# A change to a kernel

A Trainium2 kernel in Tile for eight cores. Each change is traced through the code before it is run; then its result is given, and at the end why.

## The inputs

From the reference program:

~~~python
kernel_name = 'mk_adaln_d1_jaxref_r8_900f2b'
~~~

The reference program's inputs, by name, type and shape, before any split over the cores:

~~~text
L0_attn_x: bfloat16 [8, 512, 128]
L0_attn_W_in: bfloat16 [384, 128]
L0_attn_W_zxbcdt: bfloat16 [772, 128]
L0_attn_conv_w: bfloat16 [512, 4]
L0_attn_conv_b: bfloat16 [512]
L0_attn_dt_bias: bfloat16 [4]
L0_attn_A_log: bfloat16 [4]
L0_attn_D_param: bfloat16 [4]
L0_attn_norm_pre_w: bfloat16 [128]
L0_attn_norm_gated_w: bfloat16 [256]
L0_attn_W_out: bfloat16 [128, 256]
L0_ffn_w_router: bfloat16 [128, 8]
L0_ffn_w1: bfloat16 [8, 128, 512]
L0_ffn_b1: bfloat16 [8, 512]
L0_ffn_w2: bfloat16 [8, 512, 128]
L0_ffn_b2: bfloat16 [8, 128]
L0_c: bfloat16 [8, 128]
L0_wmod: bfloat16 [128, 768]
~~~

## The kernel

This version passes the check below.

~~~python
import numpy as np
import ml_dtypes
import concourse.bass as bass
from concourse import mybir
from concourse.replica_groups import get_cc_xor_peer_info
F32 = mybir.dt.float32
BF16 = mybir.dt.bfloat16
ACT = mybir.ActivationFunctionType
ALU = mybir.AluOpType
AX = mybir.AxisListType
ET = mybir.EngineType
P = 128
T = 512
NT = 4
H = 4
NE = 8
EPS = 1e-5
LN_EXP = "natural_log_exp_and_others"
def input_shard_spec():
    core = ("core_a", "core_b", "hbm")
    return {"L0_attn_x": (core, None, None), "L0_c": (core, None)}
def _constants():
    ident = np.eye(P, dtype=np.float32)
    rot = np.zeros((P, P), np.float32)
    for o in range(P):
        rot[o ^ 4, o] = 1.0
    upper = np.triu(np.ones((P, P), np.float32))
    lower = np.tril(np.ones((P, P), np.float32), -1)
    mask = -32768.0 * lower
    consts = np.concatenate([ident, rot, upper, -upper, lower, mask], axis=1)
    inv = 1.0 / 10000.0 ** (np.arange(0, 8, 2, dtype=np.float32) / 8)
    freqs = np.arange(T, dtype=np.float32)[None, :] * inv[:, None]
    d = np.arange(P)
    cos = np.cos(freqs)[d % 4]
    sin = np.sin(freqs)[d % 4] * np.where((d % 8) < 4, -1.0, 1.0)[:, None]
    rope = np.concatenate([cos, sin], axis=1)
    return consts.astype(ml_dtypes.bfloat16), rope.astype(ml_dtypes.bfloat16)
def bc(ap, shape):
    return ap.to_broadcast(shape)
def kernel(tc, ins, outs):
    nc = tc.nc
    out = outs[0]
    consts_np, rope_np = _constants()
    consts_d = nc.inline_tensor(consts_np)
    rope_d = nc.inline_tensor(rope_np)
    V, S, G, PE, SP = nc.vector, nc.scalar, nc.gpsimd, nc.tensor, nc.sync
    A = lambda name: ins[name][:]
    with (
        tc.sbuf_pool(name="sb", bufs=1) as sb,
        tc.sbuf_pool(name="work", bufs=3) as wk,
        tc.psum_pool(name="ps", bufs=5) as ps,
        tc.psum_pool(name="pso", bufs=3) as pso,
        tc.manual_schedule(engines={ET.Activation, ET.DVE, ET.PE, ET.Pool, ET.SP}),
    ):
        def bank(dtype=F32, width=512, parts=P):
            return ps.tile([parts, width], dtype, tag="bank", name="bank")
        def obank(dtype=F32, width=512, parts=P):
            return pso.tile([parts, width], dtype, tag="obank", name="obank")
        def sbt(shape, dtype, name):
            return sb.tile(shape, dtype, name=name)
        x_sb = sbt([P, NT, P], BF16, "x_sb")
        cst = sbt([P, 6 * P], BF16, "cst")
        c_sb = sbt([P, 1], BF16, "c_sb")
        wmod = sbt([P, 6, P], BF16, "wmod")
        wq = sbt([P, P], BF16, "wq")
        rope = sbt([P, 2, T], BF16, "rope")
        wzx = sbt([P, 6, P], BF16, "wzx")
        wdt = sbt([H, P], BF16, "wdt")
        cw4 = sbt([4, T], BF16, "cw4")
        rows = sbt([6, P], BF16, "rows")
        npw = sbt([1, P], BF16, "npw")
        row1 = sbt([1, 12], BF16, "row1")
        wout = sbt([P, 2, P], BF16, "wout")
        w1 = sbt([P, NE, 512], BF16, "w1")
        w2 = sbt([P, NE, 4, P], BF16, "w2")
        b1 = sbt([NE, 512], BF16, "b1")
        b2 = sbt([NE, P], BF16, "b2")
        wr = sbt([P, NE], BF16, "wr")
        S.dma_start(out=cst[:], in_=consts_d[:])
        with nc.allow_non_contiguous_dma(reason="one column"):
            S.dma_start(out=c_sb[:], in_=A("L0_c").rearrange("o d -> d o"))
        SP.dma_start(out=x_sb[:].rearrange("p (a k) d -> p a k d", a=2), in_=A("L0_attn_x")[0].rearrange("(a p k) d -> p a k d", a=2, k=2))
        SP.dma_start(out=wmod[:], in_=A("L0_wmod").rearrange("k (m d) -> k m d", m=6))
        G.dma_start(out=wq[:], in_=A("L0_attn_W_in")[0:P, :])
        G.dma_start(out=cw4[:], in_=A("L0_attn_conv_w").rearrange("(j p) k -> j (p k)", j=4))
        SP.dma_start(out=npw[:], in_=A("L0_attn_norm_pre_w").unsqueeze(0))
        SP.dma_start(out=wzx[:], in_=A("L0_attn_W_zxbcdt")[0:768, :].rearrange("(j p) d -> p j d", p=P))
        SP.dma_start(out=wdt[:], in_=A("L0_attn_W_zxbcdt")[768:772, :])
        SP.dma_start(out=rope[:], in_=rope_d[:].rearrange("p (a t) -> p a t", a=2))
        G.dma_start(out=row1[:, 0:4], in_=A("L0_attn_dt_bias").unsqueeze(0))
        G.dma_start(out=row1[:, 4:8], in_=A("L0_attn_A_log").unsqueeze(0))
        G.dma_start(out=row1[:, 8:12], in_=A("L0_attn_D_param").unsqueeze(0))
        SP.dma_start(out=rows[0:2, :], in_=A("L0_attn_norm_gated_w").rearrange("(j p) -> j p", p=P))
        SP.dma_start(out=rows[2:6, :], in_=A("L0_attn_conv_b").rearrange("(j p) -> j p", p=P))
        SP.dma_start(out=wout[:], in_=A("L0_attn_W_out").rearrange("o (j f) -> o j f", j=2))
        SP.dma_start(out=wr[:], in_=A("L0_ffn_w_router"))
        SP.dma_start(out=b1[:], in_=A("L0_ffn_b1"))
        SP.dma_start(out=b2[:], in_=A("L0_ffn_b2"))
        for g in range(2):
            sl = slice(4 * g, 4 * g + 4)
            SP.dma_start(out=w2[:, sl], in_=A("L0_ffn_w2")[sl].rearrange("e (p c) d -> p e c d", p=P))
            SP.dma_start(out=w1[:, sl], in_=A("L0_ffn_w1")[sl].rearrange("e d h -> d e h"))
        ident, rot = cst[:, 0:P], cst[:, P:2 * P]
        upper, nupper, lower = cst[:, 2 * P:3 * P], cst[:, 3 * P:4 * P], cst[:, 4 * P:5 * P]
        mask = cst[:, 5 * P:6 * P]
        S.preload_act_table_set(LN_EXP)
        ones = sbt([P, P], BF16, "ones")
        V.memset(ones[:], 1.0)
        eps_t = sbt([P, 1], F32, "eps_t")
        V.memset(eps_t[:], EPS)
        one_t = sbt([P, 1], F32, "one_t")
        V.memset(one_t[:], 1.0)
        hp = sbt([P, 4 + T], BF16, "hp")
        G.memset(hp[:, 0:4], 0.0)
        eio = sbt([P, NE], F32, "eio")
        G.iota(eio[:], [[1, NE]], base=0, channel_multiplier=0, allow_small_or_imprecise_dtypes=True)
        def warm(n):
            w_ps = bank()
            for _ in range(n):
                PE.matmul(w_ps[:], ones[:], bc(ones[:, 0:1], [P, T]), start=True, stop=True)
        warm(6)
        st1 = sbt([P, NT, 6], F32, "st1")
        mv1 = sbt([P, NT, 2], F32, "mv1")
        sg = sbt([P, 1], F32, "sg")
        sc = sbt([P, 1], BF16, "sc")
        S.activation(sg[:], c_sb[:], ACT.Exp, scale=-1.0)
        V.bn_stats(st1[:, 0, :], x_sb[:, 0, :])
        V.bn_stats(st1[:, 1, :], x_sb[:, 1, :])
        V.bn_stats(st1[:, 2, :], x_sb[:, 2, :])
        V.tensor_scalar_add(sg[:], sg[:], 1.0)
        V.bn_stats(st1[:, 3, :], x_sb[:, 3, :])
        V.reciprocal(sg[:], sg[:])
        for t in range(NT):
            V.bn_aggr(mv1[:, t, :], st1[:, t, :])
        V.tensor_mul(sc[:], sg[:], c_sb[:])
        rs1 = sbt([P, NT, 1], F32, "rs1")
        S.activation(rs1[:], mv1[:, :, 1:2], ACT.Ln, bias=eps_t[:])
        S.activation(rs1[:], rs1[:], ACT.Exp, scale=-0.5)
        mod_ps = obank()
        for m in range(6):
            PE.matmul(mod_ps[:, m:m + 1], wmod[:, m, :], sc[:], start=True, stop=True)
        PE.matmul(mod_ps[:, P:2 * P], bc(sc[:], [P, P]), wmod[:, 5, :], start=True, stop=True)
        wqT_ps = bank()
        PE.matmul(wqT_ps[:, 0:2 * P], wq[:], cst[:, 0:2 * P], start=True, stop=True)
        cw_ps = obank()
        for k in range(4):
            PE.matmul(cw_ps[:, 4 * k:4 * k + 4], cw4[:, k::4], ident[0:4, 0:4], start=True, stop=True)
        wqT = sbt([P, 2, P], BF16, "wqT")
        S.activation(wqT[:].rearrange("p a d -> p (a d)"), wqT_ps[:, 0:2 * P], ACT.Copy)
        convf = sbt([P, 4, 4], F32, "convf")
        dtap = sbt([P, 4, 4, P], BF16, "dtap")
        wcT = sbt([P, 4, 4, P], BF16, "wcT")
        xn = sbt([P, NT, P], BF16, "xn")
        mod = sbt([P, 6], F32, "mod")
        scale1 = sbt([P, 2], F32, "scale1")
        hT = sbt([P, T], BF16, "hT")
        hT4 = hT[:].rearrange("d (a p k) -> d a k p", a=2, k=2)
        xnTs = [bank(BF16), bank(BF16)]
        for t in range(NT):
            V.tensor_scalar(xn[:, t, :], x_sb[:, t, :], mv1[:, t, 0:1], rs1[:, t, :], op0=ALU.subtract, op1=ALU.mult)
            PE.transpose(xnTs[t // 2][:, (t % 2) * P:(t % 2 + 1) * P], xn[:, t, :], ident)
            if t == 0:
                V.tensor_copy(mod[:], mod_ps[:, 0:6])
                V.tensor_copy(convf[:].rearrange("p k j -> p (k j)"), cw_ps[:, 0:16])
            if t == 1:
                V.tensor_scalar_add(scale1[:], mod[:, 1:5:3], 1.0)
        S.activation(hT4[:, 0], xnTs[0][:, 0:2 * P].rearrange("d (k p) -> d k p", k=2), ACT.Identity, scale=scale1[:, 0:1], bias=mod[:, 0:1])
        V.tensor_scalar(hT4[:, 1], xnTs[1][:, 0:2 * P].rearrange("d (k p) -> d k p", k=2), scale1[:, 0:1], mod[:, 0:1], op0=ALU.mult, op1=ALU.add)
        for j in (2, 3, 0, 1):
            G.tensor_tensor(dtap[:, j], bc(ident.unsqueeze(1), [P, 4, P]), bc(convf[:, :, j].unsqueeze(2), [P, 4, P]), op=ALU.mult)
        npw_ps = bank()
        PE.matmul(npw_ps[:, 0:1], npw[:], ones[0:1, 0:1], start=True, stop=True)
        npf = sbt([P, 1], F32, "npf")
        S.activation(npf[:], npw_ps[:, 0:1], ACT.Copy)
        wzT_ps = bank()
        for j in range(2):
            PE.matmul(wzT_ps[:, j * P:(j + 1) * P], wzx[:, j, :], ident, start=True, stop=True)
        PE.matmul(wzT_ps[:, 2 * P:2 * P + H], wdt[:], ident[0:H, 0:H], start=True, stop=True)
        wzT = sbt([P, 2 * P + H], BF16, "wzT")
        S.activation(wzT[:], wzT_ps[:, 0:2 * P + H], ACT.Copy, scale=npf[:])
        q2_ps = bank()
        PE.matmul(q2_ps[:], wqT[:, 1, :], hT[:], start=True, stop=True)
        q_ps = bank()
        PE.matmul(q_ps[:], wqT[:, 0, :], hT[:], start=True, stop=True)
        def tap_weights(j, on_act):
            pst = bank()
            PE.matmul(pst[:], wzx[:, 2 + j, :], dtap[:, j].rearrange("p k d -> p (k d)"), start=True, stop=True)
            dst = wcT[:, j].rearrange("p k d -> p (k d)")
            if on_act:
                S.activation(dst, pst[:], ACT.Copy, scale=npf[:])
            else:
                V.tensor_scalar_mul(dst, pst[:], npf[:])
        qq = sbt([P, T], BF16, "qq")
        S.activation(qq[:], q2_ps[:], ACT.Square)
        ra = sbt([P, T], BF16, "ra")
        rb = sbt([P, T], BF16, "rb")
        qT = sbt([P, T], BF16, "qT")
        V.tensor_mul(ra[:], q_ps[:], rope[:, 0, :])
        V.tensor_mul(rb[:], q2_ps[:], rope[:, 1, :])
        dt_ps = obank()
        rt = sbt([P, NT], F32, "rt")
        rtb = sbt([P, NT], BF16, "rtb")
        warm(1)
        for t in range(NT):
            PE.matmul(dt_ps[:, 16 + t:17 + t], qq[:, t * P:(t + 1) * P], ones[:, 0:1], start=True, stop=True)
        S.activation(rt[:], dt_ps[:, 16:20], ACT.Ln, bias=eps_t[:], scale=1.0 / P)
        S.activation(rtb[:], rt[:], ACT.Exp, scale=-0.5)
        tap_weights(2, True)
        prm_ps = obank()
        PE.matmul(prm_ps[:, 0:6], rows[:], ident[0:6, 0:6], start=True, stop=True)
        PE.matmul(prm_ps[:, 6:14], ones[0:1, :], row1[:, 0:8], start=True, stop=True)
        for q in range(2):
            PE.matmul(prm_ps[64 * q:64 * q + 64, 14:16], ones[0:1, 0:64], row1[:, 8 + q:12:2], start=True, stop=True)
        prf = sbt([P, 16], F32, "prf")
        S.activation(prf[:], prm_ps[:, 0:16], ACT.Copy)
        negA = sbt([P, H], F32, "negA")
        S.activation(negA[:], prf[:, 10:14], ACT.Exp)
        rq_ps = bank()
        for t in range(NT):
            PE.matmul(rq_ps[:, t * P:(t + 1) * P], bc(rtb[:, t:t + 1], [P, P]), ident, start=True, stop=True)
        for t in range(NT):
            for i, r in enumerate((ra, rb)):
                PE.matmul(dt_ps[:, t * H:(t + 1) * H], r[:, t * P:(t + 1) * P], wzT[:, 2 * P:2 * P + H], start=(i == 0), stop=(i == 1))
        tap_weights(3, True)
        warm(3)
        V.tensor_add(qT[:], ra[:], rb[:])
        dtr = sbt([P, NT, H], F32, "dtr")
        V.tensor_tensor(dtr[:], dt_ps[:, 0:16].rearrange("p (t h) -> p t h", h=H), bc(rtb[:].unsqueeze(2), [P, NT, H]), op=ALU.mult)
        V.tensor_tensor(dtr[:], dtr[:], bc(prf[:, 6:10].unsqueeze(1), [P, NT, H]), op=ALU.add)
        nab = sbt([P, NT, H], F32, "nab")
        V.scalar_tensor_tensor(nab[:], dtr[:], -1.0, dtr[:], op0=ALU.mult, op1=ALU.min)
        u = sbt([P, NT, H], F32, "u")
        S.activation(u[:], nab[:], ACT.Exp)
        l1p = sbt([P, NT, H], F32, "l1p")
        S.activation(l1p[:], u[:], ACT.Ln, bias=one_t[:])
        S.preload_act_table_set("silu_and_others")
        V.tensor_mul(hp[:, 4:], qT[:], rq_ps[:])
        tap_weights(0, False)
        tap_weights(1, False)
        lo_b = sbt([P, NT, H], F32, "lo_b")
        V.scalar_tensor_tensor(lo_b[:], u[:], -0.5, u[:], op0=ALU.mult, op1=ALU.mult)
        V.tensor_add(lo_b[:], lo_b[:], u[:])
        V.tensor_tensor(l1p[:], l1p[:], lo_b[:], op=ALU.max)
        V.tensor_tensor(l1p[:], l1p[:], u[:], op=ALU.min)
        dt = sbt([P, NT, H], F32, "dt")
        V.scalar_tensor_tensor(dt[:], dtr[:], 0.0, l1p[:], op0=ALU.max, op1=ALU.add)
        adt = sbt([P, NT, H], F32, "adt")
        V.scalar_tensor_tensor(adt[:], dt[:], -1.0, bc(negA[:].unsqueeze(1), [P, NT, H]), op0=ALU.mult, op1=ALU.mult)
        ah = sbt([P, NT, H], BF16, "ah")
        V.tensor_scalar_max(ah[:], adt[:], -120.0)
        gbr = sbt([P, P], F32, "gbr")
        S.activation(gbr[:], mod_ps[:, P:2 * P], ACT.Copy)
        def floored(dst, src, shape, name):
            sign = sbt(shape, F32, name + "_sign")
            pos = sbt(shape, F32, name + "_pos")
            neg = sbt(shape, F32, name + "_neg")
            G.tensor_scalar(sign[:], src, 0.0, None, op0=ALU.is_ge)
            G.tensor_scalar_max(pos[:], src, 0.25)
            G.tensor_scalar_min(neg[:], src, -0.25)
            G.tensor_tensor(pos[:], pos[:], neg[:], op=ALU.subtract)
            G.tensor_tensor(pos[:], pos[:], sign[:], op=ALU.mult)
            G.tensor_tensor(dst, pos[:], neg[:], op=ALU.add)
        gate = sbt([P, 1], F32, "gate")
        gbb = sbt([P, P], BF16, "gbb")
        dga = sbt([P, P], BF16, "dga")
        dD = sbt([P, 2, P], BF16, "dD")
        floored(gate[:], mod[:, 2:3], [P, 1], "ga")
        G.tensor_scalar_mul(dga[:], ident, gate[:])
        for j in range(2):
            G.tensor_scalar_mul(dD[:, j, :], ident, prf[:, 14 + j:15 + j])
        floored(gbb[:], gbr[:], [P, P], "gb")
        xbc = sbt([P, 4, T], BF16, "xbc")
        gz = sbt([P, 2, T], BF16, "gz")
        gd = sbt([P, NT, P], BF16, "gd")
        go = sbt([P, 6, P], BF16, "go")
        BT, CT = xbc[:, 2, :], xbc[:, 3, :]
        off0 = (0, 3, 5)
        def conv(j):
            cps = bank()
            for k in range(4):
                PE.matmul(cps[:], wcT[:, j, k, :], hp[:, 1 + k:1 + k + T], start=(k == 0), stop=(k == 3))
            S.activation(xbc[:, j, :], cps[:], ACT.Silu, bias=prf[:, 2 + j:3 + j])
        def zproj(j):
            zps = bank()
            PE.matmul(zps[:], wzT[:, j * P:(j + 1) * P], hp[:, 4:], start=True, stop=True)
            S.activation(gz[:, j, :], zps[:], ACT.Silu)
        def cb(c):
            g_ps = bank()
            PE.matmul(g_ps[:, 0:T - c * P], BT[:, c * P:(c + 1) * P], CT[:, c * P:], start=True, stop=True)
            V.tensor_copy(gd[:, c, :], g_ps[:, 0:P])
            if c < 3:
                V.tensor_copy(go[:, off0[c]:off0[c] + 3 - c, :], g_ps[:, P:T - c * P].rearrange("p (a l) -> p a l", l=P))
        for j in (2, 3, 0, 1):
            conv(j)
        woT_ps = bank()
        for j in range(2):
            PE.matmul(woT_ps[:, j * P:(j + 1) * P], wout[:, j, :], dga[:], start=True, stop=True)
        woT = sbt([P, 2, P], BF16, "woT")
        for j in range(2):
            V.tensor_scalar_mul(woT[:, j, :], woT_ps[:, j * P:(j + 1) * P], prf[:, j:j + 1])
        def tile_cols(t):
            a, k = divmod(t, 2)
            return slice(256 * a + k, 256 * a + 256, 2)
        xr_ps = bank()
        for t in range(NT):
            PE.matmul(xr_ps[:, t * P:(t + 1) * P], qT[:, tile_cols(t)], dga[:], start=True, stop=True)
        xr = sbt([P, NT, P], F32, "xr")
        V.tensor_add(xr[:].rearrange("p t d -> p (t d)"), xr_ps[:], x_sb[:].rearrange("p t d -> p (t d)"))
        zproj(0)
        cb(0)
        cb(1)
        zproj(1)
        cb(2)
        cb(3)
        S.preload_act_table_set(LN_EXP)
        pr_ps = obank()
        first = True
        def pair(dst, w, c0, n):
            nonlocal first
            PE.matmul(pr_ps[:, dst * H:(dst + n) * H], w, ah[:, c0:c0 + n, :].rearrange("p c h -> p (c h)"), start=first, stop=False, skip_group_check=True)
            first = False
        pair(0, lower, 0, 3)
        pair(3, lower, 0, 2)
        pair(3, ones[:], 1, 2)
        pair(5, lower, 0, 1)
        pair(5, ones[:], 1, 1)
        pair(5, ones[:], 2, 1)
        slot = {(0, 1): 0, (1, 2): 1, (2, 3): 2, (0, 2): 3, (1, 3): 4, (0, 3): 5}
        wp = sbt([P, 6, H], F32, "wp")
        S.activation(wp[:].rearrange("p a h -> p (a h)"), pr_ps[:, 0:24], ACT.Exp)
        E = sbt([P, NT, H, P], BF16, "E")
        M = sbt([P, NT, H, P], BF16, "M")
        def decay(c):
            d_ps = bank()
            d3 = d_ps[:].rearrange("p (h l) -> p h l", h=H)
            PE.matmul(d3, ident, bc(mask.unsqueeze(1), [P, H, P]), start=True, stop=False, skip_group_check=True)
            PE.matmul(d3, nupper, bc(ah[:, c, :].unsqueeze(2), [P, H, P]), start=False, stop=False, skip_group_check=True)
            for h in range(H):
                PE.matmul(d3[:, h, :], bc(ah[:, c, h:h + 1], [P, P]), upper, start=False, stop=(h == H - 1), skip_group_check=True)
            S.activation(E[:, c].rearrange("p h l -> p (h l)"), d_ps[:], ACT.Exp)
        def mask_cb(c):
            V.tensor_tensor(M[:, c], E[:, c], bc(gd[:, c, :].unsqueeze(1), [P, H, P]), op=ALU.mult)
        dl = [sbt([P, 2, P], BF16, "dl0"), sbt([P, 2, 2 * P], BF16, "dl1")]
        zs = ((1,), (2, 3))
        def decay_in(a):
            dl_ps = obank()
            n = len(zs[a])
            for j in range(2):
                for i, z in enumerate(zs[a]):
                    for q in range(2):
                        PE.matmul(dl_ps[64 * q:64 * q + 64, (j * n + i) * P:(j * n + i + 1) * P], bc(ah[:, z, 2 * j + q:2 * j + q + 1], [P, 64]), upper, start=True, stop=True)
            S.activation(dl[a][:].rearrange("p j l -> p (j l)"), dl_ps[:, 0:2 * n * P], ACT.Exp)
        xt = sbt([P, NT, H, 64], BF16, "xt")
        xd = sbt([P, NT, H, 64], BF16, "xd")
        xw = sbt([P, 6, H, 64], BF16, "xw")
        def transposed(a):
            xt_ps = pso.tile([P, 2, 2, P], BF16, tag="obank", name="xt_ps")
            for j in range(2):
                for k in range(2):
                    PE.transpose(xt_ps[:, k, j, :], xbc[:, j, (2 * a + k) * P:(2 * a + k + 1) * P], ident)
            V.tensor_copy(xt[:, 2 * a:2 * a + 2].rearrange("p c h e -> p (c h e)"), xt_ps[:].rearrange("p c j e -> p (c j e)"))
            G.tensor_tensor(xd[:, 2 * a:2 * a + 2].rearrange("p c h e -> p (c h) e"), xt[:, 2 * a:2 * a + 2].rearrange("p c h e -> p (c h) e"), bc(dt[:, 2 * a:2 * a + 2].rearrange("p c h -> p (c h)").unsqueeze(2), [P, 2 * H, 64]), op=ALU.mult)
        def scaled(eng, a, c, n):
            eng.tensor_tensor(xw[:, a:a + n].rearrange("p c h e -> p (c h) e"), xt[:, c:c + n].rearrange("p c h e -> p (c h) e"), bc(wp[:, a:a + n].rearrange("p c h -> p (c h)").unsqueeze(2), [P, n * H, 64]), op=ALU.mult)
        transposed(0)
        transposed(1)
        V.tensor_mul(wp[:, 0:3], wp[:, 0:3], dt[:, 0:3])
        V.tensor_mul(wp[:, 3:5], wp[:, 3:5], dt[:, 0:2])
        V.tensor_mul(wp[:, 5:6], wp[:, 5:6], dt[:, 0:1])
        scaled(V, 0, 0, 1)
        scaled(G, 3, 0, 2)
        scaled(G, 5, 0, 1)
        scaled(G, 1, 1, 2)
        decay(0)
        decay(1)
        decay_in(0)
        mask_cb(0)
        mask_cb(1)
        decay(2)
        decay(3)
        decay_in(1)
        w2g = sbt([P, NE, 4, P], BF16, "w2g")
        b2g = sbt([NE, P], BF16, "b2g")
        for e in range(NE):
            G.tensor_tensor(w2g[:, e], w2[:, e], bc(gbb[:].unsqueeze(1), [P, 4, P]), op=ALU.mult)
            if e == 1:
                G.tensor_mul(b2g[:], b2[:], gbb[0:NE, :])
        yg = [sbt([P, 2, 256], BF16, "yg%d" % a) for a in range(2)]
        ysq = [sbt([P, 2, 256], BF16, "ysq%d" % a) for a in range(2)]
        yo = [sbt([P, 2, len(zs[a]) * P], BF16, "yo%d" % a) for a in range(2)]
        y_bank = [None, None]
        def y_skip(a):
            y_ps = bank()
            y_bank[a] = y_ps[:].rearrange("p (j l) -> p j l", j=2)
            for j in range(2):
                PE.matmul(y_bank[a][:, j, :], dD[:, j, :], xbc[:, j, 256 * a:256 * a + 256], start=(j == 0), stop=False, skip_group_check=True)
        def y_off(a):
            o_ps = obank()
            n = len(zs[a])
            for j in range(2):
                for i, z in enumerate(zs[a]):
                    for c in range(z):
                        PE.matmul(o_ps[:, (j * n + i) * P:(j * n + i + 1) * P], xw[:, slot[(c, z)], 2 * j:2 * j + 2, :].rearrange("p h e -> p (h e)"), go[:, off0[c] + z - c - 1, :], start=(c == 0), stop=(c == z - 1))
            V.tensor_mul(yo[a][:].rearrange("p j l -> p (j l)"), o_ps[:, 0:2 * n * P], dl[a][:].rearrange("p j l -> p (j l)"))
        def y_diag(a):
            for j in range(2):
                for c in (2 * a, 2 * a + 1):
                    for q in range(2):
                        h = 2 * j + q
                        PE.matmul(y_bank[a][64 * q:64 * q + 64, j, (c - 2 * a) * P:(c - 2 * a + 1) * P], xd[:, c, h, :], M[:, c, h, :], start=False, stop=False, skip_group_check=True)
        def y_sum(a):
            PE.matmul(y_bank[a][:, :, 256 - len(zs[a]) * P:], ident, yo[a][:], start=False, stop=True, skip_group_check=True)
        def y_gate(a):
            V.tensor_mul(yg[a][:], y_bank[a], gz[:, :, 256 * a:256 * a + 256])
        a_bank, s_bank = [None, None], [None, None]
        def out_proj(a):
            a_bank[a] = bank()
            for k in range(2):
                for j in range(2):
                    PE.matmul(a_bank[a][:, k * P:(k + 1) * P], yg[a][:, j, k::2], woT[:, j, :], start=(j == 0), stop=(j == 1))
        def y_norm(a):
            s_bank[a] = obank()
            for k in range(2):
                for j in range(2):
                    PE.matmul(s_bank[a][:, k:k + 1], ysq[a][:, j, k::2], ones[:, 0:1], start=(j == 0), stop=(j == 1))
        rg = sbt([P, NT], F32, "rg")
        x1 = sbt([P, NT, P], F32, "x1")
        st2 = sbt([P, NT, 6], F32, "st2")
        mv2 = sbt([P, NT, 2], F32, "mv2")
        rs2 = sbt([P, NT], F32, "rs2")
        xn2 = sbt([P, NT, P], BF16, "xn2")
        h2T = [sbt([P, 256], BF16, "h2T%d" % a) for a in range(2)]
        mhalf = sbt([P, 2], F32, "mhalf")
        G.memset(mhalf[:], -0.5)
        def x1_half(a):
            for k in range(2):
                t = 2 * a + k
                V.scalar_tensor_tensor(x1[:, t, :], a_bank[a][:, k * P:(k + 1) * P], rg[:, t:t + 1], xr[:, t, :], op0=ALU.mult, op1=ALU.add)
        def stats(a):
            for t in (2 * a, 2 * a + 1):
                V.bn_stats(st2[:, t, :], x1[:, t, :])
            for t in (2 * a, 2 * a + 1):
                V.bn_aggr(mv2[:, t, :], st2[:, t, :])
        def normed(a):
            xnT2 = bank(BF16)
            for k in range(2):
                t = 2 * a + k
                V.tensor_scalar(xn2[:, t, :], x1[:, t, :], mv2[:, t, 0:1], rs2[:, t:t + 1], op0=ALU.subtract, op1=ALU.mult)
                PE.transpose(xnT2[:, k * P:(k + 1) * P], xn2[:, t, :], ident)
            return xnT2
        def h2_half(a, xnT2):
            V.tensor_scalar(h2T[a][:], xnT2[:, 0:256], scale1[:, 1:2], mod[:, 3:4], op0=ALU.mult, op1=ALU.add)
        y_skip(0)
        y_off(0)
        y_diag(0)
        y_sum(0)
        y_gate(0)
        S.activation(ysq[0][:], yg[0][:], ACT.Square)
        y_skip(1)
        y_off(1)
        mask_cb(2)
        mask_cb(3)
        out_proj(0)
        y_diag(1)
        y_norm(0)
        S.activation(rg[:, 0:2], s_bank[0][:, 0:2], ACT.Ln, bias=eps_t[:], scale=1.0 / 256)
        S.activation(rg[:, 0:2], rg[:, 0:2], ACT.Exp, scale=-0.5)
        y_sum(1)
        x1_half(0)
        stats(0)
        S.activation(rs2[:, 0:2], mv2[:, 0:2, 1], ACT.Ln, bias=eps_t[:])
        S.activation(rs2[:, 0:2], rs2[:, 0:2], ACT.Exp, scale=-0.5)
        S.preload_act_table(ACT.Gelu_apprx_tanh)
        y_gate(1)
        out_proj(1)
        warm(4)
        xnT2 = normed(0)
        V.tensor_mul(ysq[1][:], yg[1][:], yg[1][:])
        h2_half(0, xnT2)
        y_norm(1)
        b1_ps = pso.tile([P, 4, NE], F32, tag="obank", name="b1_ps")
        for c in range(4):
            PE.matmul(b1_ps[:, c, :], b1[:, c::4], ident[0:NE, 0:NE], start=True, stop=True)
        b1f = sbt([P, 4, NE], F32, "b1f")
        V.tensor_copy(b1f[:], b1_ps[:])
        V.tensor_scalar(rg[:, 2:4], s_bank[1][:, 0:2], 1.0 / 256, EPS, op0=ALU.mult, op1=ALU.add)
        G.tensor_tensor(rg[:, 2:4], rg[:, 2:4], mhalf[:], op=ALU.pow)
        lg = sbt([P, NT, NE], F32, "lg")
        top = sbt([P, NT, 8], F32, "top")
        tix = sbt([P, NT, 8], mybir.dt.uint32, "tix")
        ex = sbt([P, NT, NE], F32, "ex")
        exd = sbt([P, NT, NE], F32, "exd")
        th = sbt([P, NT, NE], F32, "th")
        den = sbt([P, NT, 1], F32, "den")
        tif = sbt([P, NT, 2], F32, "tif")
        sel = sbt([P, NT, NE], F32, "sel")
        sel2 = sbt([P, NT, NE], F32, "sel2")
        wgt = sbt([P, NT, NE], F32, "wgt")
        wgb = sbt([P, NT, NE], BF16, "wgb")
        wT = [sbt([NE, 256], BF16, "wT%d" % a) for a in range(2)]
        acc = sbt([P, NT, P], F32, "acc")
        def router_a(a):
            s2 = slice(2 * a, 2 * a + 2)
            lg_ps = obank()
            for k in range(2):
                PE.matmul(lg_ps[:, k * NE:(k + 1) * NE], h2T[a][:, k * P:(k + 1) * P], wr[:], start=True, stop=True)
            V.tensor_copy(lg[:, s2].rearrange("p t e -> p (t e)"), lg_ps[:, 0:2 * NE])
            for t in (2 * a, 2 * a + 1):
                V.max(top[:, t, :], lg[:, t, :])
            for t in (2 * a, 2 * a + 1):
                V.max_index(tix[:, t, :], top[:, t, :], lg[:, t, :])
            V.tensor_tensor(ex[:, s2], lg[:, s2], bc(top[:, s2, 0:1], [P, 2, NE]), op=ALU.subtract)
            V.tensor_copy(tif[:, s2], tix[:, s2, 0:2])
            S.activation(th[:, s2].rearrange("p t e -> p (t e)"), ex[:, s2].rearrange("p t e -> p (t e)"), ACT.Tanh, scale=0.5)
        def router_b(a):
            s2 = slice(2 * a, 2 * a + 2)
            eio3 = bc(eio[:].unsqueeze(1), [P, 2, NE])
            V.tensor_scalar(exd[:, s2], th[:, s2], -1.0, 1.0, op0=ALU.mult, op1=ALU.add)
            V.tensor_tensor(sel[:, s2], eio3, bc(tif[:, s2, 0:1], [P, 2, NE]), op=ALU.is_equal)
            V.reciprocal(exd[:, s2], exd[:, s2])
            V.tensor_tensor(sel2[:, s2], eio3, bc(tif[:, s2, 1:2], [P, 2, NE]), op=ALU.is_equal)
            V.scalar_tensor_tensor(ex[:, s2], th[:, s2], 1.0, exd[:, s2], op0=ALU.add, op1=ALU.mult)
            V.tensor_add(sel[:, s2], sel[:, s2], sel2[:, s2])
            V.reduce_sum(den[:, s2], ex[:, s2], axis=AX.X)
            V.tensor_mul(sel[:, s2], sel[:, s2], ex[:, s2])
            V.reciprocal(den[:, s2], den[:, s2])
            V.tensor_tensor(wgt[:, s2], sel[:, s2], bc(den[:, s2], [P, 2, NE]), op=ALU.mult)
            V.tensor_copy(wgb[:, s2], wgt[:, s2])
        def router_c1(a):
            wT_ps = pso.tile([NE, 256], BF16, tag="obank", name="wT_ps")
            for k in range(2):
                PE.transpose(wT_ps[:, k * P:(k + 1) * P], wgb[:, 2 * a + k, :], ident)
            V.tensor_copy(wT[a][:], wT_ps[:])
        def router_c2(a):
            bb_ps = obank()
            for k in range(2):
                PE.matmul(bb_ps[:, k * P:(k + 1) * P], wT[a][:, k * P:(k + 1) * P], b2g[:], start=True, stop=True)
            V.tensor_add(acc[:, 2 * a:2 * a + 2].rearrange("p t d -> p (t d)"), bb_ps[:, 0:256], x1[:, 2 * a:2 * a + 2].rearrange("p t d -> p (t d)"))
        mine = [sbt([P, 2, P], BF16, "mine%d" % a) for a in range(2)]
        EARLY = 2
        steps = [(0, e, c) for e in range(EARLY) for c in range(4)]
        steps += [(2, e, c) for e in range(EARLY, NE) for c in range(4)]
        steps += [(1, e, c) for e in range(EARLY) for c in range(4)]
        hts = {}
        o_cur = None
        def up(part, e, c):
            h_ps = bank()
            ht = wk.tile([P, T], BF16, tag="ht%d" % c, name="ht")
            n = 512 if part == 2 else 256
            for a in ((0, 1) if part == 2 else (part,)):
                o = 256 * a if part == 2 else 0
                PE.matmul(h_ps[:, o:o + 256], w1[:, e, c::4], h2T[a][:], start=True, stop=True)
            S.activation(ht[:, 0:n], h_ps[:, 0:n], ACT.Gelu_apprx_tanh, bias=b1f[:, c, e:e + 1])
            hts[(part, e, c)] = ht
        def down(part, e, c):
            nonlocal o_cur
            if c == 0:
                o_cur = obank()
            ht = hts.pop((part, e, c))
            tiles = range(4) if part == 2 else range(2)
            for t in tiles:
                PE.matmul(o_cur[:, t * P:(t + 1) * P], ht[:, t * P:(t + 1) * P], w2g[:, e, c, :], start=(c == 0 and t == 0), stop=(c == 3), skip_group_check=True)
            if c == 3:
                for i in tiles:
                    t = i + 2 * (part == 1)
                    last = (e == NE - 1 and t < 2) or (part == 1 and e == EARLY - 1)
                    dst = mine[t // 2][:, t % 2, :] if last else acc[:, t, :]
                    V.scalar_tensor_tensor(dst, o_cur[:, i * P:(i + 1) * P], wgt[:, t, e:e + 1], acc[:, t, :], op0=ALU.mult, op1=ALU.add)
        pend = 0
        def downs(n):
            nonlocal pend
            for _ in range(n):
                down(*steps[pend])
                pend += 1
        for i, step in enumerate(steps):
            if i == 8:
                h2_half(1, xnT2)
            up(*step)
            if i == 1:
                router_a(0)
                x1_half(1)
                stats(1)
                V.tensor_scalar_add(rs2[:, 2:4], mv2[:, 2:4, 1], EPS)
                G.tensor_tensor(rs2[:, 2:4], rs2[:, 2:4], mhalf[:], op=ALU.pow)
                router_b(0)
            if i == 6:
                router_c1(0)
                xnT2 = normed(1)
                router_c2(0)
            if i == 9:
                router_a(1)
                router_b(1)
            if i == 12:
                router_c1(1)
            if i == 13:
                router_c2(1)
            if i >= 7:
                downs(1)
                if i % 4 == 0 and i - pend > 3:
                    downs(1)
        downs(len(steps) - pend)
        every = [sbt([P, 8, 256], BF16, "every%d" % a) for a in range(2)]
        flat = [m[:].rearrange("p k d -> p (k d)") for m in mine]
        out4 = out.rearrange("b (a p k) d -> a p b (k d)", a=2, k=2)
        with tc.collective(replica_groups=[list(range(8))], shared_outs=[ev[:] for ev in every], sems=2) as cc:
            for arm in tc.SwitchCoreId([ET.Pool, ET.SP], n=128):
                r = arm.logical % 8
                base = arm.logical - r
                if r:
                    peer = get_cc_xor_peer_info(arm.logical, r)
                    for a in range(2):
                        cc.remote_dma(every[a][:, r, :], flat[a], remote_sem=cc.sems[a], pid=peer.peer_pid, routing_id=peer.peer_routing_id, dma_engine_mask=peer.peer_dma_mask)
                else:
                    cc.wait_entry_barrier(synchronizes=[ev[:] for ev in every])
                    n = 0
                    for q in range(1, 8):
                        n += bin(get_cc_xor_peer_info(base + q, q).peer_dma_mask).count("1")
                    for a in range(2):
                        SP.dma_start(out=out4[a, :, 0, :], in_=flat[a])
                        cc.wait_inc(cc.sems[a], n, acquire=[every[a][:]])
                        SP.dma_start(out=out4[a, :, 1:8, :], in_=every[a][:, 1:8, :])
~~~

## The check

Each version is built for the chip and then run in the instruction-level simulator with its race detector on. The run must end, and the outputs must be finite and agree with the reference within bounds. A version can fail by a data race, a semaphore race, a deadlock, NaN or inf, wrong values, a read of memory that it has not written, or a refusal by the build. The simulator fills memory that was never written with NaN and refuses most reads of bytes that still belong to an earlier tile. Tile gives a tile its slot at its first write; tiles of one tag take their slots in the order in which the code first writes them, while other ready work may be reordered; a deadlock over slots is found when the kernel is built.

## Change 1, to the kernel above

~~~diff
--- before.py
+++ after.py
@@ -26,8 +26,8 @@
         rot[o ^ 4, o] = 1.0
     upper = np.triu(np.ones((P, P), np.float32))
     lower = np.tril(np.ones((P, P), np.float32), -1)
-    mask = -32768.0 * lower
-    consts = np.concatenate([ident, rot, upper, -upper, lower, mask], axis=1)
+    shift = np.eye(P, k=-1, dtype=np.float32) * 32768.0
+    consts = np.concatenate([ident, rot, upper, -upper, lower, shift], axis=1)
     inv = 1.0 / 10000.0 ** (np.arange(0, 8, 2, dtype=np.float32) / 8)
     freqs = np.arange(T, dtype=np.float32)[None, :] * inv[:, None]
     d = np.arange(P)
@@ -48,8 +48,9 @@
     with (
         tc.sbuf_pool(name="sb", bufs=1) as sb,
         tc.sbuf_pool(name="work", bufs=3) as wk,
-        tc.psum_pool(name="ps", bufs=5) as ps,
+        tc.psum_pool(name="ps", bufs=4) as ps,
         tc.psum_pool(name="pso", bufs=3) as pso,
+        tc.psum_pool(name="psw", bufs=1) as psw,
         tc.manual_schedule(engines={ET.Activation, ET.DVE, ET.PE, ET.Pool, ET.SP}),
     ):
         def bank(dtype=F32, width=512, parts=P):
@@ -76,10 +77,10 @@
         b1 = sbt([NE, 512], BF16, "b1")
         b2 = sbt([NE, P], BF16, "b2")
         wr = sbt([P, NE], BF16, "wr")
+        SP.dma_start(out=x_sb[:].rearrange("p (a k) d -> p a k d", a=2), in_=A("L0_attn_x")[0].rearrange("(a p k) d -> p a k d", a=2, k=2))
         S.dma_start(out=cst[:], in_=consts_d[:])
         with nc.allow_non_contiguous_dma(reason="one column"):
-            S.dma_start(out=c_sb[:], in_=A("L0_c").rearrange("o d -> d o"))
-        SP.dma_start(out=x_sb[:].rearrange("p (a k) d -> p a k d", a=2), in_=A("L0_attn_x")[0].rearrange("(a p k) d -> p a k d", a=2, k=2))
+            SP.dma_start(out=c_sb[:], in_=A("L0_c").rearrange("o d -> d o"))
         SP.dma_start(out=wmod[:], in_=A("L0_wmod").rearrange("k (m d) -> k m d", m=6))
         G.dma_start(out=wq[:], in_=A("L0_attn_W_in")[0:P, :])
         G.dma_start(out=cw4[:], in_=A("L0_attn_conv_w").rearrange("(j p) k -> j (p k)", j=4))
@@ -102,23 +103,25 @@
             SP.dma_start(out=w1[:, sl], in_=A("L0_ffn_w1")[sl].rearrange("e d h -> d e h"))
         ident, rot = cst[:, 0:P], cst[:, P:2 * P]
         upper, nupper, lower = cst[:, 2 * P:3 * P], cst[:, 3 * P:4 * P], cst[:, 4 * P:5 * P]
-        mask = cst[:, 5 * P:6 * P]
+        shift = cst[:, 5 * P:6 * P]
         S.preload_act_table_set(LN_EXP)
         ones = sbt([P, P], BF16, "ones")
         V.memset(ones[:], 1.0)
         eps_t = sbt([P, 1], F32, "eps_t")
         V.memset(eps_t[:], EPS)
+        mhalf = sbt([P, 2], F32, "mhalf")
+        V.memset(mhalf[:], -0.5)
         one_t = sbt([P, 1], F32, "one_t")
         V.memset(one_t[:], 1.0)
         hp = sbt([P, 4 + T], BF16, "hp")
         G.memset(hp[:, 0:4], 0.0)
         eio = sbt([P, NE], F32, "eio")
         G.iota(eio[:], [[1, NE]], base=0, channel_multiplier=0, allow_small_or_imprecise_dtypes=True)
+        w_ps = psw.tile([P, T], F32, name="w_ps")
         def warm(n):
-            w_ps = bank()
             for _ in range(n):
                 PE.matmul(w_ps[:], ones[:], bc(ones[:, 0:1], [P, T]), start=True, stop=True)
-        warm(6)
+        warm(8)
         st1 = sbt([P, NT, 6], F32, "st1")
         mv1 = sbt([P, NT, 2], F32, "mv1")
         sg = sbt([P, 1], F32, "sg")
@@ -147,6 +150,8 @@
             PE.matmul(cw_ps[:, 4 * k:4 * k + 4], cw4[:, k::4], ident[0:4, 0:4], start=True, stop=True)
         wqT = sbt([P, 2, P], BF16, "wqT")
         S.activation(wqT[:].rearrange("p a d -> p (a d)"), wqT_ps[:, 0:2 * P], ACT.Copy)
+        gbr = sbt([P, P], F32, "gbr")
+        S.activation(gbr[:], mod_ps[:, P:2 * P], ACT.Copy)
         convf = sbt([P, 4, 4], F32, "convf")
         dtap = sbt([P, 4, 4, P], BF16, "dtap")
         wcT = sbt([P, 4, 4, P], BF16, "wcT")
@@ -156,14 +161,13 @@
         hT = sbt([P, T], BF16, "hT")
         hT4 = hT[:].rearrange("d (a p k) -> d a k p", a=2, k=2)
         xnTs = [bank(BF16), bank(BF16)]
+        V.tensor_copy(mod[:], mod_ps[:, 0:6])
+        V.tensor_scalar_add(scale1[:], mod[:, 1:5:3], 1.0)
         for t in range(NT):
             V.tensor_scalar(xn[:, t, :], x_sb[:, t, :], mv1[:, t, 0:1], rs1[:, t, :], op0=ALU.subtract, op1=ALU.mult)
             PE.transpose(xnTs[t // 2][:, (t % 2) * P:(t % 2 + 1) * P], xn[:, t, :], ident)
-            if t == 0:
-                V.tensor_copy(mod[:], mod_ps[:, 0:6])
+            if t == 1:
                 V.tensor_copy(convf[:].rearrange("p k j -> p (k j)"), cw_ps[:, 0:16])
-            if t == 1:
-                V.tensor_scalar_add(scale1[:], mod[:, 1:5:3], 1.0)
         S.activation(hT4[:, 0], xnTs[0][:, 0:2 * P].rearrange("d (k p) -> d k p", k=2), ACT.Identity, scale=scale1[:, 0:1], bias=mod[:, 0:1])
         V.tensor_scalar(hT4[:, 1], xnTs[1][:, 0:2 * P].rearrange("d (k p) -> d k p", k=2), scale1[:, 0:1], mod[:, 0:1], op0=ALU.mult, op1=ALU.add)
         for j in (2, 3, 0, 1):
@@ -178,13 +182,26 @@
         PE.matmul(wzT_ps[:, 2 * P:2 * P + H], wdt[:], ident[0:H, 0:H], start=True, stop=True)
         wzT = sbt([P, 2 * P + H], BF16, "wzT")
         S.activation(wzT[:], wzT_ps[:, 0:2 * P + H], ACT.Copy, scale=npf[:])
+        warm(2)
         q2_ps = bank()
         PE.matmul(q2_ps[:], wqT[:, 1, :], hT[:], start=True, stop=True)
         q_ps = bank()
         PE.matmul(q_ps[:], wqT[:, 0, :], hT[:], start=True, stop=True)
-        def tap_weights(j, on_act):
-            pst = bank()
+        prm_ps = obank()
+        PE.matmul(prm_ps[:, 0:6], rows[:], ident[0:6, 0:6], start=True, stop=True)
+        PE.matmul(prm_ps[:, 6:14], ones[0:1, :], row1[:, 0:8], start=True, stop=True)
+        for q in range(2):
+            PE.matmul(prm_ps[64 * q:64 * q + 64, 14:16], ones[0:1, 0:64], row1[:, 8 + q:12:2], start=True, stop=True)
+        prf = sbt([P, 16], F32, "prf")
+        S.activation(prf[:], prm_ps[:, 0:16], ACT.Copy)
+        negA = sbt([P, H], F32, "negA")
+        S.activation(negA[:], prf[:, 10:14], ACT.Exp)
+        def tap_matmul(j):
+            pst = obank()
             PE.matmul(pst[:], wzx[:, 2 + j, :], dtap[:, j].rearrange("p k d -> p (k d)"), start=True, stop=True)
+            return pst
+        def tap_weights(j, on_act, pst=None):
+            pst = pst or tap_matmul(j)
             dst = wcT[:, j].rearrange("p k d -> p (k d)")
             if on_act:
                 S.activation(dst, pst[:], ACT.Copy, scale=npf[:])
@@ -206,23 +223,15 @@
         S.activation(rt[:], dt_ps[:, 16:20], ACT.Ln, bias=eps_t[:], scale=1.0 / P)
         S.activation(rtb[:], rt[:], ACT.Exp, scale=-0.5)
         tap_weights(2, True)
-        prm_ps = obank()
-        PE.matmul(prm_ps[:, 0:6], rows[:], ident[0:6, 0:6], start=True, stop=True)
-        PE.matmul(prm_ps[:, 6:14], ones[0:1, :], row1[:, 0:8], start=True, stop=True)
-        for q in range(2):
-            PE.matmul(prm_ps[64 * q:64 * q + 64, 14:16], ones[0:1, 0:64], row1[:, 8 + q:12:2], start=True, stop=True)
-        prf = sbt([P, 16], F32, "prf")
-        S.activation(prf[:], prm_ps[:, 0:16], ACT.Copy)
-        negA = sbt([P, H], F32, "negA")
-        S.activation(negA[:], prf[:, 10:14], ACT.Exp)
+        tap_weights(3, True)
         rq_ps = bank()
         for t in range(NT):
             PE.matmul(rq_ps[:, t * P:(t + 1) * P], bc(rtb[:, t:t + 1], [P, P]), ident, start=True, stop=True)
         for t in range(NT):
             for i, r in enumerate((ra, rb)):
                 PE.matmul(dt_ps[:, t * H:(t + 1) * H], r[:, t * P:(t + 1) * P], wzT[:, 2 * P:2 * P + H], start=(i == 0), stop=(i == 1))
-        tap_weights(3, True)
-        warm(3)
+        pst0, pst1 = tap_matmul(0), tap_matmul(1)
+        warm(1)
         V.tensor_add(qT[:], ra[:], rb[:])
         dtr = sbt([P, NT, H], F32, "dtr")
         V.tensor_tensor(dtr[:], dt_ps[:, 0:16].rearrange("p (t h) -> p t h", h=H), bc(rtb[:].unsqueeze(2), [P, NT, H]), op=ALU.mult)
@@ -235,8 +244,8 @@
         S.activation(l1p[:], u[:], ACT.Ln, bias=one_t[:])
         S.preload_act_table_set("silu_and_others")
         V.tensor_mul(hp[:, 4:], qT[:], rq_ps[:])
-        tap_weights(0, False)
-        tap_weights(1, False)
+        tap_weights(0, False, pst0)
+        tap_weights(1, False, pst1)
         lo_b = sbt([P, NT, H], F32, "lo_b")
         V.scalar_tensor_tensor(lo_b[:], u[:], -0.5, u[:], op0=ALU.mult, op1=ALU.mult)
         V.tensor_add(lo_b[:], lo_b[:], u[:])
@@ -248,8 +257,9 @@
         V.scalar_tensor_tensor(adt[:], dt[:], -1.0, bc(negA[:].unsqueeze(1), [P, NT, H]), op0=ALU.mult, op1=ALU.mult)
         ah = sbt([P, NT, H], BF16, "ah")
         V.tensor_scalar_max(ah[:], adt[:], -120.0)
-        gbr = sbt([P, P], F32, "gbr")
-        S.activation(gbr[:], mod_ps[:, P:2 * P], ACT.Copy)
+        ahm = sbt([P, NT, H, P], BF16, "ahm")
+        for c in range(NT):
+            V.tensor_tensor(ahm[:, c], bc(shift.unsqueeze(1), [P, H, P]), bc(ah[:, c, :].unsqueeze(2), [P, H, P]), op=ALU.add)
         def floored(dst, src, shape, name):
             sign = sbt(shape, F32, name + "_sign")
             pos = sbt(shape, F32, name + "_pos")
@@ -307,12 +317,26 @@
         xr = sbt([P, NT, P], F32, "xr")
         V.tensor_add(xr[:].rearrange("p t d -> p (t d)"), xr_ps[:], x_sb[:].rearrange("p t d -> p (t d)"))
         zproj(0)
+        zproj(1)
+        S.preload_act_table_set(LN_EXP)
+        xt = sbt([P, NT, H, 64], BF16, "xt")
+        xd = sbt([P, NT, H, 64], BF16, "xd")
+        xw = sbt([P, 6, H, 64], BF16, "xw")
+        def transposed(a):
+            xt_ps = pso.tile([P, 2, 2, P], BF16, tag="obank", name="xt_ps")
+            for j in range(2):
+                for k in range(2):
+                    PE.transpose(xt_ps[:, k, j, :], xbc[:, j, (2 * a + k) * P:(2 * a + k + 1) * P], ident)
+            V.tensor_copy(xt[:, 2 * a:2 * a + 2].rearrange("p c h e -> p (c h e)"), xt_ps[:].rearrange("p c j e -> p (c j e)"))
+            G.tensor_tensor(xd[:, 2 * a:2 * a + 2].rearrange("p c h e -> p (c h) e"), xt[:, 2 * a:2 * a + 2].rearrange("p c h e -> p (c h) e"), bc(dt[:, 2 * a:2 * a + 2].rearrange("p c h -> p (c h)").unsqueeze(2), [P, 2 * H, 64]), op=ALU.mult)
+        def scaled(eng, a, c, n):
+            eng.tensor_tensor(xw[:, a:a + n].rearrange("p c h e -> p (c h) e"), xt[:, c:c + n].rearrange("p c h e -> p (c h) e"), bc(wp[:, a:a + n].rearrange("p c h -> p (c h)").unsqueeze(2), [P, n * H, 64]), op=ALU.mult)
         cb(0)
+        transposed(0)
+        transposed(1)
         cb(1)
-        zproj(1)
         cb(2)
         cb(3)
-        S.preload_act_table_set(LN_EXP)
         pr_ps = obank()
         first = True
         def pair(dst, w, c0, n):
@@ -333,8 +357,7 @@
         def decay(c):
             d_ps = bank()
             d3 = d_ps[:].rearrange("p (h l) -> p h l", h=H)
-            PE.matmul(d3, ident, bc(mask.unsqueeze(1), [P, H, P]), start=True, stop=False, skip_group_check=True)
-            PE.matmul(d3, nupper, bc(ah[:, c, :].unsqueeze(2), [P, H, P]), start=False, stop=False, skip_group_check=True)
+            PE.matmul(d3, nupper, ahm[:, c], start=True, stop=False, skip_group_check=True)
             for h in range(H):
                 PE.matmul(d3[:, h, :], bc(ah[:, c, h:h + 1], [P, P]), upper, start=False, stop=(h == H - 1), skip_group_check=True)
             S.activation(E[:, c].rearrange("p h l -> p (h l)"), d_ps[:], ACT.Exp)
@@ -350,20 +373,6 @@
                     for q in range(2):
                         PE.matmul(dl_ps[64 * q:64 * q + 64, (j * n + i) * P:(j * n + i + 1) * P], bc(ah[:, z, 2 * j + q:2 * j + q + 1], [P, 64]), upper, start=True, stop=True)
             S.activation(dl[a][:].rearrange("p j l -> p (j l)"), dl_ps[:, 0:2 * n * P], ACT.Exp)
-        xt = sbt([P, NT, H, 64], BF16, "xt")
-        xd = sbt([P, NT, H, 64], BF16, "xd")
-        xw = sbt([P, 6, H, 64], BF16, "xw")
-        def transposed(a):
-            xt_ps = pso.tile([P, 2, 2, P], BF16, tag="obank", name="xt_ps")
-            for j in range(2):
-                for k in range(2):
-                    PE.transpose(xt_ps[:, k, j, :], xbc[:, j, (2 * a + k) * P:(2 * a + k + 1) * P], ident)
-            V.tensor_copy(xt[:, 2 * a:2 * a + 2].rearrange("p c h e -> p (c h e)"), xt_ps[:].rearrange("p c j e -> p (c j e)"))
-            G.tensor_tensor(xd[:, 2 * a:2 * a + 2].rearrange("p c h e -> p (c h) e"), xt[:, 2 * a:2 * a + 2].rearrange("p c h e -> p (c h) e"), bc(dt[:, 2 * a:2 * a + 2].rearrange("p c h -> p (c h)").unsqueeze(2), [P, 2 * H, 64]), op=ALU.mult)
-        def scaled(eng, a, c, n):
-            eng.tensor_tensor(xw[:, a:a + n].rearrange("p c h e -> p (c h) e"), xt[:, c:c + n].rearrange("p c h e -> p (c h) e"), bc(wp[:, a:a + n].rearrange("p c h -> p (c h)").unsqueeze(2), [P, n * H, 64]), op=ALU.mult)
-        transposed(0)
-        transposed(1)
         V.tensor_mul(wp[:, 0:3], wp[:, 0:3], dt[:, 0:3])
         V.tensor_mul(wp[:, 3:5], wp[:, 3:5], dt[:, 0:2])
         V.tensor_mul(wp[:, 5:6], wp[:, 5:6], dt[:, 0:1])
@@ -376,9 +385,6 @@
         decay_in(0)
         mask_cb(0)
         mask_cb(1)
-        decay(2)
-        decay(3)
-        decay_in(1)
         w2g = sbt([P, NE, 4, P], BF16, "w2g")
         b2g = sbt([NE, P], BF16, "b2g")
         for e in range(NE):
@@ -430,8 +436,6 @@
         rs2 = sbt([P, NT], F32, "rs2")
         xn2 = sbt([P, NT, P], BF16, "xn2")
         h2T = [sbt([P, 256], BF16, "h2T%d" % a) for a in range(2)]
-        mhalf = sbt([P, 2], F32, "mhalf")
-        G.memset(mhalf[:], -0.5)
         def x1_half(a):
             for k in range(2):
                 t = 2 * a + k
@@ -450,21 +454,26 @@
             return xnT2
         def h2_half(a, xnT2):
             V.tensor_scalar(h2T[a][:], xnT2[:, 0:256], scale1[:, 1:2], mod[:, 3:4], op0=ALU.mult, op1=ALU.add)
+        decay(2)
+        y_off(0)
         y_skip(0)
-        y_off(0)
+        decay(3)
+        decay_in(1)
         y_diag(0)
+        mask_cb(2)
         y_sum(0)
+        warm(2)
         y_gate(0)
         S.activation(ysq[0][:], yg[0][:], ACT.Square)
+        mask_cb(3)
         y_skip(1)
         y_off(1)
-        mask_cb(2)
-        mask_cb(3)
         out_proj(0)
         y_diag(1)
         y_norm(0)
         S.activation(rg[:, 0:2], s_bank[0][:, 0:2], ACT.Ln, bias=eps_t[:], scale=1.0 / 256)
         S.activation(rg[:, 0:2], rg[:, 0:2], ACT.Exp, scale=-0.5)
+        warm(1)
         y_sum(1)
         x1_half(0)
         stats(0)
@@ -472,17 +481,17 @@
         S.activation(rs2[:, 0:2], rs2[:, 0:2], ACT.Exp, scale=-0.5)
         S.preload_act_table(ACT.Gelu_apprx_tanh)
         y_gate(1)
-        out_proj(1)
-        warm(4)
-        xnT2 = normed(0)
-        V.tensor_mul(ysq[1][:], yg[1][:], yg[1][:])
-        h2_half(0, xnT2)
-        y_norm(1)
         b1_ps = pso.tile([P, 4, NE], F32, tag="obank", name="b1_ps")
         for c in range(4):
             PE.matmul(b1_ps[:, c, :], b1[:, c::4], ident[0:NE, 0:NE], start=True, stop=True)
         b1f = sbt([P, 4, NE], F32, "b1f")
+        warm(4)
+        out_proj(1)
+        xnT2 = normed(0)
+        V.tensor_mul(ysq[1][:], yg[1][:], yg[1][:])
         V.tensor_copy(b1f[:], b1_ps[:])
+        h2_half(0, xnT2)
+        y_norm(1)
         V.tensor_scalar(rg[:, 2:4], s_bank[1][:, 0:2], 1.0 / 256, EPS, op0=ALU.mult, op1=ALU.add)
         G.tensor_tensor(rg[:, 2:4], rg[:, 2:4], mhalf[:], op=ALU.pow)
         lg = sbt([P, NT, NE], F32, "lg")
@@ -537,7 +546,7 @@
                 PE.matmul(bb_ps[:, k * P:(k + 1) * P], wT[a][:, k * P:(k + 1) * P], b2g[:], start=True, stop=True)
             V.tensor_add(acc[:, 2 * a:2 * a + 2].rearrange("p t d -> p (t d)"), bb_ps[:, 0:256], x1[:, 2 * a:2 * a + 2].rearrange("p t d -> p (t d)"))
         mine = [sbt([P, 2, P], BF16, "mine%d" % a) for a in range(2)]
-        EARLY = 2
+        EARLY = 3
         steps = [(0, e, c) for e in range(EARLY) for c in range(4)]
         steps += [(2, e, c) for e in range(EARLY, NE) for c in range(4)]
         steps += [(1, e, c) for e in range(EARLY) for c in range(4)]
@@ -573,8 +582,6 @@
                 down(*steps[pend])
                 pend += 1
         for i, step in enumerate(steps):
-            if i == 8:
-                h2_half(1, xnT2)
             up(*step)
             if i == 1:
                 router_a(0)
@@ -583,21 +590,23 @@
                 V.tensor_scalar_add(rs2[:, 2:4], mv2[:, 2:4, 1], EPS)
                 G.tensor_tensor(rs2[:, 2:4], rs2[:, 2:4], mhalf[:], op=ALU.pow)
                 router_b(0)
-            if i == 6:
+            if i >= 6:
+                downs(1)
+            if i == 9:
                 router_c1(0)
-                xnT2 = normed(1)
+            if i == 10:
                 router_c2(0)
-            if i == 9:
+            if i == 11:
+                h2_half(1, normed(1))
+            if i == 14:
                 router_a(1)
                 router_b(1)
-            if i == 12:
+            if i == 18:
                 router_c1(1)
-            if i == 13:
+            if i == 19:
                 router_c2(1)
-            if i >= 7:
+            if i >= 20 and i % 6 == 0 and i - pend > 2:
                 downs(1)
-                if i % 4 == 0 and i - pend > 3:
-                    downs(1)
         downs(len(steps) - pend)
         every = [sbt([P, 8, 256], BF16, "every%d" % a) for a in range(2)]
         flat = [m[:].rearrange("p k d -> p (k d)") for m in mine]
~~~

### Trace

1. The diff in order.
   - Constants: the 128x128 block `mask` becomes `shift`, a subdiagonal of 32768.
   - Pools: `ps` drops from 5 to 4 bufs, `pso` stays at 3, and a new `psw` has 1.
   - Loads: the x load moves up, and `c_sb` moves from the S queue to SP.
   - `mhalf` is memset early on V. `w_ps` becomes one lasting tile, and warm counts change.
   - `gbr` moves up, the `mod`/`scale1` copies move ahead of the t loop, and `convf` moves to t == 1.
   - `prm_ps`/`prf`/`negA` move up. Tap matmuls use tag `obank` and may be issued ahead as `pst0`, `pst1`.
   - `ahm` [128,4,4,128] BF16 is new, and `decay` has one matmul less.
   - `zproj(1)` and `transposed` move up. `decay(2)`, `decay(3)`, `decay_in(1)` and `mask_cb(2/3)` are interleaved with the y stages.
   - `b1_ps` moves ahead of `out_proj(1)`.
   - EARLY goes from 2 to 3. In the step loop, `downs`, `router_c1`, `router_c2`, `normed(1)` and `h2_half(1)` get new trip numbers.

2. PSUM space: 4 + 3 + 1 = 8 banks. `w_ps` is [128,512] F32, 2 KiB per partition, exactly one bank. The Trainium skill (PSUM) gives 8 banks per partition, so it fits. Every warm matmul has start and stop, and nobody reads `w_ps`. Closed.

3. Does `shift` still mask, given that BF16 near 32768 cannot hold a small addend? `nupper` as stationary operand gives d[m,l] = -sum over k<=m of (ah[k] + shift[k,l]).
   `np.eye(P, k=-1)` is nonzero at k = l+1, so -32768 enters exactly when m >= l+1, the strict lower triangle that `mask` covered. The rounded element (32768 + ah, at worst near 32640) is also summed only there. For m <= l every element is 0 + ah, exact in BF16.
   In the masked part, the positive remainder is at most 127 * 120 = 15240, so the argument stays below -17000 and Exp gives 0. The first matmul is start=True and writes all 512 columns, so the four per-head matmuls accumulate onto it. Closed.

4. `ahm` is written on V from `shift` and `ah`, both in SBUF from partition 0, after `V.tensor_scalar_max(ah[:], ...)`. It costs 4 KiB per partition, far from the limit. Legal.

5. Do the tap tiles starve `obank` (3 slots)? First writes are in the order mod_ps, cw_ps, prm_ps, dt_ps, pst(2), pst(3), pst0, pst1.
   - dt_ps takes the slot of mod_ps, whose readers (`gbr` on S, `mod` on V) are earlier.
   - pst(2) takes the slot of cw_ps after `convf`, and pst(3) that of prm_ps after `prf`.
   - pst0 and pst1 take those of pst(2) and pst(3) after their S copies.
   At that point dt_ps, pst0 and pst1 are live. V reads dt_ps into `dtr`, then reads pst0 and pst1. The next obank tile is `xt_ps`, much later. No cycle.

6. `gbr` on S and `mod` on V read one bank of mod_ps. The skill's PSUM page counts read against read on one bank and quadrant as a collision. Tile serializes two engines on the same bank within one tensor, and S waits only for PE here, so order exists. Closed.

7. `bank` with 4 slots: wqT_ps, xnTs[0], xnTs[1], npw_ps, then wzT_ps after the `wqT` copy, q2_ps after the S read of xnTs[0], and q_ps after its neighbour. In the y part, y_bank[0] stays live across `decay(3)`, whose d_ps is freed by its Exp. Later a_bank[1] coexists with xnT2 and then with h_ps tiles, and V frees a_bank[1] at i = 1. Enough.

8. Are the new y orders sound? `y_off(0)` needs xw slot 0 (V), `go`, and dl[0], all earlier. `mask_cb(2)` reads E[:,2] from `decay(2)`, already issued. `y_diag(1)` needs M[:,2] and M[:,3], and `mask_cb(3)` precedes it. The open group in y_bank[0] shares no bank with d_ps or dl_ps, so their start flags clear nothing of it. All Silu calls precede the LN_EXP preload. `mhalf` is written long before either pow. Closed.

9. Step list with EARLY = 3: 12 steps of part 0 (i 0..11), 20 of part 2 (i 12..31), 12 of part 1 (i 32..43). Part 2 first reads h2T[1] at i = 12, and `h2_half(1, normed(1))` is issued at the end of i = 11. Closed. With a lag of 6, seven steps are outstanding, so at most two `ht` tiles per tag against 3 slots.

10. Is `acc` seeded before the first expert adds to it? Its seed is in `router_c2`: `V.tensor_add(acc[:, 2 * a:2 * a + 2]..., bb_ps[:, 0:256], x1...)`. The only other writer is `down` at c == 3, which also reads it: `V.scalar_tensor_tensor(dst, o_cur[...], wgt[:, t, e:e + 1], acc[:, t, :], ...)`.
    - i = 6: `if i >= 6: downs(1)` runs step 0, (0,0,0).
    - i = 7: (0,0,1).
    - i = 8: (0,0,2).
    - i = 9: (0,0,3), so c == 3 and V reads acc[:,0,:] and acc[:,1,:]. Only after that does i = 9 issue `router_c1(0)`.
    - i = 10: step 4, then `router_c2(0)` writes acc[:,0:2].
    So the read at i = 9 precedes the first write of those bytes. In the old text the seed was at i = 6 and step 3 came at i = 10, which was sound.

11. Could reordering rescue it? `manual_schedule` names DVE, and both instructions are on V and touch the same bytes, so Tile keeps the read ahead of the later write. `acc` is a fresh `sbt` tile with no memset or DMA. For these tiles `last` is false at e = 0, so dst is `acc` too.
    The bytes read are unwritten (NaN in the simulator). Afterwards `router_c2(0)` overwrites acc[:,0:2], so even with harmless bytes expert 0's contribution would be lost for tokens of tiles 0 and 1.

12. The other half: `router_c2(1)` at i = 19 seeds acc[:,2:4]. The first read of that half is step 15 (2,3,3), which runs at i = 21 (pend = 15). Sound. `wgt` of half 1 is written at i = 14, also in time.

13. The masking, slot and bank changes close. The fault is the read of `acc` at i = 9, one trip before its seed, certain on every schedule. It is met as a read of never written memory. The NaN it would carry, or the lost expert term, comes only after. Forecast: an uninitialised read.

Verdict before the run: it reads memory that it has not written, or goes out of bounds (chance of passing: 3 in 100).

### Result

The version read memory that it had not written, or went out of bounds.

~~~text
concourse.bass_interp.WorkerFailure: Worker process crashed during simulation: 1 (exit code 1), 2 (exit code 1), 3 (exit code 1), 4 (exit code 1), 5 (exit code 1), 6 (exit code 1), 7 (exit code 1), 8 (exit code 1)
Worker 1 raised RuntimeError: Attempt to read data for sbuf tensor acc_645 (id: 118) accessed memory that's uninitialized
(The other workers' errors are in this exception's `raised`, and on stderr.)
~~~

## Trying a fix

Step 10 found this: `acc_645` in the message is `acc`, read at i = 9 by `down(0, 0, 3)` before `router_c2(0)` seeds it at i = 10. The seed must precede that read, and `router_c1(0)`, which supplies `wT[0]`, must precede the seed. Half 1 is already in order.

~~~diff
--- before.py
+++ after.py
@@ -593,7 +593,7 @@
             if i >= 6:
                 downs(1)
-            if i == 9:
+            if i == 7:
                 router_c1(0)
-            if i == 10:
+            if i == 8:
                 router_c2(0)
             if i == 11:
~~~

`router_c2(0)` now writes `acc[:, 0:2]` at i = 8, and the first `acc` read follows at i = 9; `wgb` is ready from `router_b(0)` at i = 1. The new cost is that `wT_ps` and `bb_ps` coexist with the open `o_cur`: three `obank` tiles on three slots, all read on V without needing a later tile. A wrong value or race hidden behind the first stop remains possible, but none shows in the later steps. Chance of passing: 90 in 100.

The patched version passed the check.

The run confirms that with `router_c1(0)` at i = 7 and `router_c2(0)` at i = 8 the outputs agree with the reference and no second fault shows; the patched version was not run on a chip. The patch cures the fault, since expert 0 now adds to the seed. The try counted one `obank` tile too many: the matmuls into `bb_ps` read `wT[0]`, which the last read of `wT_ps` writes, so `wT_ps` is free before `bb_ps` is written and at most two of the three tiles are live at once. No part of the change is given up. Placing both calls above `downs(1)`, the seed as late as i = 9, would be another place to mend.

## Why change 1 failed

The deciding rule is in the code: `down` at c == 3 adds to what `acc` holds, so the seed in `router_c2` must be issued before the first accumulation. Before the change, the seed at i = 6 stood ahead of the first c == 3 step.

A chip would be harmed too (not run): the later seed overwrites whatever expert 0 added for tiles 0 and 1, so tokens routed to expert 0 lose that term.

The trace in hindsight. The forecast was right, and step 10 decided it with the correct trips for the failing version. One number in step 10 is false: in the kernel before the change, "step 3 came at i = 10". There `downs` starts at i = 7, and at i = 8 the test `i % 4 == 0 and i - pend > 3` (8 - 2 = 6) adds a second, so steps 1 and 2 run at i = 8 and step 3 at i = 9. The seed at i = 6 still precedes it, so the conclusion holds. The patched version keeps the shift mask, pools and reordered y stages, so its pass supports steps 3, 5, 7 and 8 in simulation.

To carry over. When a change moves a pipelined consumer earlier or a seed later in a stepped loop, list per trip the first accumulation that reads the buffer and check that its seeding write is issued before it, including the order inside one trip.
